# Top-2 mixture of gated recurrence mixers followed by a routed expert MLP

A Trainium2 kernel in raw Bass, and a series of changes to it. Each change is traced through the code, then its result is given.

The kernel walks over batches with `iterations`: a first run, a loop of two runs per trip, and `last`, which cuts the final batch into two chunks of 512 tokens. Each batch has `EVAC` = 48 products, which PE forms in the three banks of `ps_main` from high and low fp16 parts. The scalar engine evacuates them through Sigmoid and Tanh, and the vector and pool engines multiply, scan, weigh and add the pieces into `acc`. The previous batch's normalisation, routing and expert layer are interleaved with the current batch's pieces, and the sync engine issues the DMAs. Counting semaphores carry every dependence between engines and, through the linkers, chains within the vector engine, with thresholds derived from the batch, chunk and piece numbers.

## The inputs

The reference program's inputs, by name, type and shape:

~~~text
L0_attn_x: float32 [8, 1024, 256]
L0_attn_Wg: float32 [4, 256, 256]
L0_attn_bg: float32 [4, 256]
L0_attn_Wv: float32 [4, 256, 256]
L0_attn_bv: float32 [4, 256]
L0_attn_Wd: float32 [4, 256, 256]
L0_attn_bd: float32 [4, 256]
L0_attn_gate_W: float32 [256, 4]
L0_ffn_ln_g: float32 [256]
L0_ffn_ln_b: float32 [256]
L0_ffn_bn_g: float32 [256]
L0_ffn_bn_b: float32 [256]
L0_ffn_bn_mean: float32 [256]
L0_ffn_bn_var: float32 [256]
L0_ffn_Wr: float32 [256, 8]
L0_ffn_br: float32 [8]
L0_ffn_W_down: float32 [8, 256, 64]
L0_ffn_b_down: float32 [8, 64]
L0_ffn_W_up: float32 [8, 64, 256]
L0_ffn_b_up: float32 [8, 256]
~~~

## The kernel

This version passes the check below. Parts that the changes do not touch are left out, as marked.

~~~python
from collections import namedtuple
from contextlib import ExitStack
import concourse.bass as bass
from concourse import mybir
ALU = mybir.AluOpType
ACT = mybir.ActivationFunctionType
AX = mybir.AxisListType
F32 = mybir.dt.float32
F16 = mybir.dt.float16
I32 = mybir.dt.int32
P = 128
EPS = 1e-5
X_SCALE = 2.0 ** 11
W_SCALE = 2.0 ** 8
H_SCALE = 2.0 ** 6
Q_W = 1 / (X_SCALE * W_SCALE)
GATE, DECAY, VALUE = range(3)
KINDS = (GATE, DECAY, VALUE)
BANKS = 3
CHUNK = 512
Batch = namedtuple("Batch", "n par cut")
Piece = namedtuple("Piece", "q plane c")
def mixer_kernel(nc, x, Wg, bg, Wv, bv, Wd, bd, gate_W, ln_g, ln_b, bn_g, bn_b, bn_mean, bn_var,
                 Wr, br, W_down, b_down, W_up, b_up, out):
    B, S, D = x.shape
    M = Wg.shape[0]
    E, _, H = W_down.shape
    KT = D // P
    T = S // P
    C = S // CHUNK
    PLANES = M * KT
    EVAC = PLANES * 3 * C
    ADDS = PLANES - KT
    assert KT == 2 and T == 8 and C == 2 and M == 4 and 2 * H == P and EVAC % BANKS == 0
    assert B % 2 == 0 and B >= 4
    BIAS = {GATE: 0, VALUE: PLANES, DECAY: 2 * PLANES}
    LN_G, LN_B, BN_G, BN_B, BN_MEAN, BN_VAR = (3 * PLANES + KT * j for j in range(6))
    B_DOWN = BN_VAR + KT
    VECS = B_DOWN + E
    UP1 = KT * 2 * H
    UP2 = UP1 + D
    HB = UP2 + D
    EXPERT = HB + 2
    x_t = x.rearrange("b (t p) d -> b p t d", p=P)
    out_t = out.rearrange("b (t p) d -> b p t d", p=P)
    comb_dram = nc.dram_tensor("comb_dram", [2, M * S], F32, kind="Internal").ap()
    with ExitStack() as ctx:
        def sb(name, shape, dt=F32):
            return ctx.enter_context(nc.sbuf_tensor(name, shape, dt))
        def sem(name):
            return ctx.enter_context(nc.semaphore(name))
# ... lines 52 to 88 left out
            "p (e k) j -> p e k j", k=KT)
        up_stage = resid[:]
        up_bias_stage = acc[:, 1].rearrange("p a (e j) -> p (a e) j", j=D)
        stats = {k: sb("stats_" + k, [P, T, 6]) for k in "xaty"}
        moments = {k: sb("moments_" + k, [P, 5, T]) for k in "xaty"}
        root_in = {k: sb("root_in_" + k, [P, T]) for k in "xaty"}
        root = {k: sb("root_" + k, [P, T]) for k in "xaty"}
        mul_by = {k: sb("mul_by_" + k, [P, T]) for k in "xty"}
        mean = {k: sb("mean_" + k, [P, T]) for k in "xt"}
        add_y = sb("add_y", [P, T])
        shift_a = sb("shift_a", [P, T])
        logit = sb("logit", [P, T, M])
        beats = sb("beats", [P, 6, T])
        rank = sb("rank", [P, T, M])
        chosen = sb("chosen", [P, T, M])
        chosen_logit = sb("chosen_logit", [P, T, M])
        pair_sum = sb("pair_sum", [P, T])
        margin = sb("margin", [P, T, M])
        share = sb("share", [P, T, M])
# ... lines 108 to 115 left out
        ps_main = ctx.enter_context(nc.psum_tensor("ps_main", [P, BANKS, CHUNK], F32))
        ps_aux = ctx.enter_context(nc.psum_tensor("ps_aux", [P, 4, CHUNK], F32))
        ps_misc = ctx.enter_context(nc.psum_tensor("ps_misc", [P, CHUNK], F32))
# ... lines 119 to 146 left out
        xh_ready, xl_ready = sem("xh_ready"), sem("xl_ready")
        gates_done, mix_link, margin_ready = sem("gates_done"), sem("mix_link"), sem("margin_ready")
        share_ready, comb_ready, comb_turned = sem("share_ready"), sem("comb_ready"), sem("comb_turned")
        comb_copied, comb_saved = sem("comb_copied"), sem("comb_saved")
        comb_loaded = [sem(f"comb_loaded{m}") for m in range(M)]
        a_turned, a_link, a_root_in, a_root = sem("a_turned"), sem("a_link"), sem("a_root_in"), sem("a_root")
        t_free, t_ready, t_link = sem("t_free"), sem("t_ready"), sem("t_link")
        t_root_in, t_root, t_scaled, u_ready, u_turned = (
            sem("t_root_in"), sem("t_root"), sem("t_scaled"), sem("u_ready"), sem("u_turned"))
        uh_ready, ul_ready = sem("uh_ready"), sem("ul_ready")
        route_link, z_ready, route_done = sem("route_link"), sem("z_ready"), sem("route_done")
        delta_ready, sig_ready, index_ready = sem("delta_ready"), sem("sig_ready"), sem("index_ready")
        index_seen, expert_loaded = sem("index_seen"), sem("expert_loaded")
        down_done, hp_ready = sem("down_done"), sem("hp_ready")
        h_ready, hh_ready = sem("h_ready"), sem("hh_ready")
        up_in_ready, up_done = sem("up_in_ready"), sem("up_done")
        y_link, y_root_in, y_root, out_link = sem("y_link"), sem("y_root_in"), sem("y_root"), sem("out_link")
        y_scaled = sem("y_scaled")
        y_used, y_normed = sem("y_used"), sem("y_normed")
        out_ready, out_stored = sem("out_ready"), sem("out_stored")
        MIX_LINKS, ROUTE_LINKS, STAT_LINKS, OUT_LINKS = 12, 12, 4, 2
        def iterations(eng, run, last):
            def turn(j, r):
                return Batch(2 * j + r, r % 2, False)
            run(turn(0, 0), turn(0, 1), None)
            with eng.Fori(0, B // 2 - 1) as j:
                for r in (1, 2):
                    run(turn(j, r), turn(j, r + 1), turn(j, r - 1))
            last(Batch(B - 1, 1, True), turn(0, B - 2))
        def chunk(c):
            return slice(c * CHUNK, (c + 1) * CHUNK)
        def tile(t):
            return slice(t * P, (t + 1) * P)
        def chunks(c):
            return range(C) if c is None else (c,)
        def tokens(c):
            return slice(0, S) if c is None else chunk(c)
        def tiles(c):
            return range(T) if c is None else range(c * T // C, (c + 1) * T // C)
        def span(c):
            return slice(tiles(c)[0], tiles(c)[-1] + 1)
        def units(c):
            return C if c is None else 1
        def done(b, c=None):
            return C * b.n + (C if c is None else c + 1)
        def pieces(b):
            if b.cut:
                return [Piece(PLANES * c + p, p, c) for c in range(C) for p in range(PLANES)]
            return [Piece(p, p, None) for p in range(PLANES)]
        def banks(b):
            return [(pc, c, kind) for pc in pieces(b) for c in chunks(pc.c) for kind in KINDS]
        def banks_before(pc):
            return 3 * pc.q * (C if pc.c is None else 1)
        def adds_before(pc):
            return ADDS * (pc.c or 0) + max(pc.plane - KT, 0)
        y_rows = x_in[:, 0]
        def staged(buf, pc, c):
            return buf[:, pc.q % 2, tokens(c) if pc.c is None else chunk(pc.q // 2 % 2)]
        def states(pc):
            return hid[:, pc.q % 4, tokens(None) if pc.c is None else chunk(pc.q // 4 % 2)]
        def t_rows(b):
            return x_in[:, b.par] if b.cut else resid
        block = ctx.enter_context(nc.Block())
        @block.sync
        def _(sp):
            def load_x(b):
                for c in range(C):
                    sp.dma_start(x_in[:, b.par, span(c)],
                                 x_t[bass.ds(b.n, 1), :, span(c)].rearrange("a p t d -> p (a t) d")
                                 ).then_inc(x_loaded[c], 16)
            def load_mixer(m):
                for kind, w in ((GATE, Wg), (DECAY, Wd), (VALUE, Wv)):
                    sp.dma_start(w_stage[:, m % 2, kind], w[m].rearrange("(k p) e -> p k e", p=P)
                                 ).then_inc(w_loaded[m][kind], 16)
            def load_comb(nx, m):
                sp.dma_start(comb_all[:, m, :],
                             comb_dram[nx.par, m * S:(m + 1) * S].rearrange("(a s) -> a s", a=1)
                             .broadcast_to([P, S])).then_inc(comb_loaded[m], 16)
            def save_comb(nx):
                sp.wait_ge(comb_copied, nx.n + 1)
                sp.dma_start(comb_dram[nx.par].rearrange("(r p) -> r p", p=P), comb_rows[:]
                             ).then_inc(comb_saved, 16)
                sp.wait_ge(comb_saved, 16 * nx.n + 16)
# ... lines 230 to 233 left out
                sp.dma_start(expert[:].bitcast(I32),
                             experts[:].bitcast(I32)[:, bass.ds(e, 1), :].rearrange("p a c -> p (a c)")
                             ).then_inc(expert_loaded, 16)
            def store(pv):
                sp.wait_ge(out_ready, done(pv))
                sp.dma_start(out_t[bass.ds(pv.n, 1)].rearrange("a p t d -> p (a t) d"), resid[:]
                             ).then_inc(out_stored, 16)
            first = Batch(0, 0, False)
            sp.sem_inc(t_free, 1)
            load_x(first)
            row = 0
            for v in (bg, bv, bd):
                sp.dma_start(vec_rows[row:row + PLANES, :], v.rearrange("m (k p) -> (m k) p", p=P)
                             ).then_inc(vecs_loaded, 16)
                row += PLANES
            for v in (ln_g, ln_b, bn_g, bn_b, bn_mean, bn_var):
                sp.dma_start(vec_rows[row:row + KT, :], v.rearrange("(k p) -> k p", p=P)
                             ).then_inc(vecs_loaded, 16)
                row += KT
            for a in range(2):
                sp.dma_start(vec_rows[row:row + E, a * H:(a + 1) * H], b_down).then_inc(vecs_loaded, 16)
            load_mixer(0)
            sp.dma_start(gw_stage[:], gate_W.rearrange("(k p) m -> p k m", p=P)).then_inc(gw_loaded, 16)
            load_mixer(1)
            sp.dma_start(wr[:], Wr.rearrange("(k p) e -> p k e", p=P)).then_inc(misc_loaded, 16)
            sp.dma_start(br_all[:], br.rearrange("(a e) -> a e", a=1).broadcast_to([P, E])).then_inc(misc_loaded, 16)
            for k in range(KT):
                for a in range(2):
                    sp.dma_start(down_stage[:, :, k, a * H:(a + 1) * H],
                                 W_down[:, k * P:(k + 1) * P, :].rearrange("e p h -> p e h")
                                 ).then_inc(experts_loaded, 16)
# ... lines 265 to 277 left out
            def run(bt, nx, pv):
                if pv:
                    sp.wait_ge(t_ready, done(pv))
                load_x(nx)
                if pv:
# ... lines 283 to 294 left out
            def last(bt, pv):
                load_expert(pv)
                load_expert(bt)
                store(pv)
                for c in range(C):
                    sp.wait_ge(out_ready, done(bt, c))
                    sp.dma_start(out_t[bt.n, :, span(c)], t_rows(bt)[:, span(c)]).then_inc(out_stored, 16)
                sp.wait_ge(out_stored, 16 * (B + C - 1))
            iterations(sp, run, last)
        @block.gpsimd
        def _(pool):
# ... lines 306 to 313 left out
            for e in range(E):
                pool.memset(order8[:, e:e + 1], float(E - e)).then_inc(pool_consts, 1)
            def power(key, ready, rooted, b, c=None):
                pool.wait_ge(ready, done(b, c))
                pool.tensor_tensor(root[key][:, span(c)], root_in[key][:, span(c)], neg_half[:, span(c)],
                                   ALU.pow).then_inc(rooted, units(c))
            pool.wait_ge(pool_consts, 2 + M + E)
            for c in range(C):
                power("x", x_root_in, x_root, Batch(0, 0, False), c)
            def bn_power():
                pool.wait_ge(bn_root_in, 1)
                pool.tensor_tensor(small[:, 1], small[:, 0], neg_half[:, 0:KT], ALU.pow).then_inc(bn_root, 1)
            def multiply(bt, pc):
                pool.wait_ge(main_read, EVAC * bt.n + banks_before(pc) + 3 * len(chunks(pc.c)))
                v = staged(value_s, pc, pc.c)
                pool.tensor_tensor(v, staged(gate_s, pc, pc.c), v, ALU.mult).then_inc(input_ready, 1)
            def add(bt, pc):
                pool.wait_ge(weighed, PLANES * bt.n + pc.q + 1)
                if pc.plane >= 2 * KT:
                    pool.wait_ge(summed, ADDS * bt.n + adds_before(pc) - KT + 1)
                a = acc[:, bt.par, pc.plane % KT, tokens(pc.c)]
                pool.tensor_tensor(a, a, states(pc), ALU.add).then_inc(summed, 1)
# ... lines 336 to 354 left out
            def last(bt, pv):
                pcs = pieces(bt)
                add(pv, pieces(pv)[-1])
                for pc in pcs[:-1]:
                    if pc.q == 2:
                        power("a", a_root_in, a_root, pv)
                    multiply(bt, pc)
                    if pc.q == 3:
                        power("t", t_root_in, t_root, pv)
                    if pc.q == 14:
                        power("a", a_root_in, a_root, bt, 0)
                    if pc.q >= 2 and pcs[pc.q - 1].plane >= KT:
                        add(bt, pcs[pc.q - 1])
                    if pc.q == 11:
                        power("y", y_root_in, y_root, pv)
                add(bt, pcs[-2])
                power("t", t_root_in, t_root, bt, 0)
                power("a", a_root_in, a_root, bt, 1)
                power("t", t_root_in, t_root, bt, 1)
                for c in range(C):
                    power("y", y_root_in, y_root, bt, c)
            iterations(pool, run, last)
        @block.scalar
        def _(act):
            first = Batch(0, 0, False)
            def mixer_high(m):
                for kind in KINDS:
                    act.wait_ge(w_loaded[m][kind], 16)
                    act.activation(w_hi[:, 3 * m + kind], w_stage[:, m % 2, kind], ACT.Copy, scale=W_SCALE
                                   ).then_inc(w_hi_ready, 1)
            def high_x(nx, c=None):
                act.wait_ge(x_turned, done(nx, c if nx is first else None))
                for cc in chunks(c):
                    for k in range(KT):
                        act.activation(xh[:, nx.par, k, chunk(cc)], ps_aux[:, KT * cc + k], ACT.Copy
                                       ).then_inc(xh_ready, 1)
            def shares(nx):
                act.wait_ge(margin_ready, nx.n + 1)
                act.activation(share[:], margin[:], ACT.Sigmoid).then_inc(share_ready, 1)
            def evacuate(bt, i, bank, first):
                pc, c, kind = bank
                m, half = divmod(pc.plane, KT)
                col = BIAS[kind] + KT * m + half
                fresh = i - banks_before(pc) < 3
                behind = 3 if bt.cut and pc.q >= 2 else 1
                if fresh and not (first and pc.q < 2) and not (bt.cut and pc.q in (2, 3)):
                    if kind == GATE:
                        act.wait_ge(input_ready, PLANES * bt.n + pc.q - behind)
                    if kind == DECAY:
                        act.wait_ge(scanned, PLANES * bt.n + pc.q - behind)
                buf = {GATE: gate_s, DECAY: decay_s, VALUE: value_s}[kind]
                act.wait_ge(main_filled, EVAC * bt.n + i + 1)
                act.activation(staged(buf, pc, c), ps_main[:, i % BANKS],
                               ACT.Tanh if kind == VALUE else ACT.Sigmoid,
                               bias=vecs[:, col:col + 1], scale=Q_W).then_inc(main_read, 1)
                if kind == VALUE and c == chunks(pc.c)[-1]:
                    act.wait_ge(main_read, EVAC * bt.n + i)
                    d = staged(decay_s, pc, pc.c)
                    act.activation(d, d, ACT.Copy, bias=0.001, scale=0.998).then_inc(decay_ready, 1)
            def high_u(pv, c=None):
                act.wait_ge(u_turned, done(pv, c if pv.cut else None))
                for cc in chunks(c):
                    for k in range(KT):
                        act.activation(uh[:, k, chunk(cc)], ps_aux[:, KT * cc + k], ACT.Copy,
                                       accum_out=u_sums[:, k, cc:cc + 1]).then_inc(uh_ready, 1)
            def router_sigmoids(pv):
                act.wait_ge(delta_ready, pv.n + 1)
                act.activation(r8[:, 1], r8[:, 0], ACT.Sigmoid)
                act.activation(r8[:, 2], r8[:, 0], ACT.Sigmoid, scale=-1.0).then_inc(sig_ready, 1)
            def hidden_part(pv, c):
                act.wait_ge(down_done, done(pv, c))
                act.activation(h32[H:P, chunk(c)], ps_aux[H:P, 2 + c], ACT.Identity,
                               bias=expert[H:P, HB:HB + 2].bitcast(F32), scale=Q_W * H_SCALE).then_inc(hp_ready, 1)
            def high_h(pv, c):
                act.wait_ge(h_ready, done(pv, c))
                act.activation(up_in1[0:H, chunk(c)], h32[0:H, chunk(c)], ACT.Relu).then_inc(hh_ready, 1)
# ... lines 431 to 434 left out
            act.wait_ge(gw_loaded, 16)
            act.activation(gw[:, :, 0], gw_stage[:], ACT.Copy, scale=W_SCALE).then_inc(gw_hi_ready, 1)
            high_x(first, 1)
            act.wait_ge(vecs_ready, 1)
# ... lines 439 to 458 left out
            def scale_rows(ts):
                for t in ts:
                    act.activation(y_rows[:, t], ps_tok[:, t], ACT.Identity, bias=add_y[:, t:t + 1],
                                   scale=mul_by["y"][:, t:t + 1]).then_inc(y_normed, 1)
            def last(bt, pv):
                for i, bank in enumerate(banks(bt)):
# ... lines 465 to 467 left out
                    if i in (23, 24):
                        high_u(pv, i - 23)
                    if i == 27:
                        router_sigmoids(pv)
                    if i in (34, 35):
                        hidden_part(pv, i - 34)
                    if i in (36, 37):
                        high_h(pv, i - 36)
                    evacuate(bt, i, bank, False)
                for c in range(C):
                    high_u(bt, c)
                router_sigmoids(bt)
                for c in range(C):
                    hidden_part(bt, c)
                for c in range(C):
                    high_h(bt, c)
                for c in range(C):
                    act.wait_ge(y_scaled, B + c)
                    scale_rows(tiles(c))
            iterations(act, run, last)
        @block.vector
        def _(dve):
            def linker(sem_, base, unit=1):
                count = [0]
# ... lines 492 to 496 left out
            def chunk_linker(sem_, links, b, c):
                return linker(sem_, C * links * b.n + links * (c or 0), units(c))
            def moments_of(key, rows, link, c=None):
# ... lines 500 to 508 left out
                link(dve.scalar_tensor_tensor(mom[:, 4], mom[:, 3], D / 4, mom[:, 1], ALU.mult, ALU.add))
            def low_matrix(m, kind):
                dve.wait_ge(w_hi_ready, 3 * m + kind + 1)
                dve.scalar_tensor_tensor(w_lo[:, 3 * m + kind], w_stage[:, m % 2, kind], W_SCALE,
                                         w_hi[:, 3 * m + kind], ALU.mult, ALU.subtract).then_inc(w_lo_ready, 1)
            def mixer_low(m):
                for kind in KINDS:
                    low_matrix(m, kind)
            def x_moments(nx, c=None):
                for cc in chunks(c):
                    dve.wait_ge(x_loaded[cc], 16 * nx.n + 16)
                moments_of("x", lambda t: x_in[:, nx.par, t], chunk_linker(x_link, STAT_LINKS, nx, c), c)
                dve.tensor_scalar(root_in["x"][:, span(c)], moments["x"][:, 4, span(c)], 1 / D, EPS,
                                  ALU.mult, ALU.add).then_inc(x_root_in, units(c))
            def normalise(key, rows, root_ready, scaled, ready, b, c=None):
                dve.wait_ge(root_ready, done(b, c))
                s = span(c)
                dve.tensor_scalar(mul_by[key][:, s], root[key][:, s], X_SCALE, None, ALU.mult)
                dve.tensor_scalar(mean[key][:, s], moments[key][:, 0, s], 0.5, None, ALU.mult
                                  ).then_inc(scaled, units(c))
                dve.wait_ge(scaled, done(b, c))
                for t in tiles(c):
                    ins = dve.tensor_scalar(normed[:, t], rows[:, t], mean[key][:, t:t + 1],
                                            mul_by[key][:, t:t + 1], ALU.subtract, ALU.mult)
                ins.then_inc(ready, units(c))
            def normalise_x(nx, c=None):
                normalise("x", x_in[:, nx.par], x_root, x_scaled, x_normed, nx, c)
            def normalise_t(pv, c=None):
                normalise("t", t_rows(pv), t_root, t_scaled, u_ready, pv, c)
            def low_x(nx, c=None):
                for cc in chunks(c):
                    for k in range(KT):
                        dve.wait_ge(xh_ready, KT * C * nx.n + KT * cc + k + 1)
                        dve.tensor_tensor(xl[:, nx.par, k, chunk(cc)], ps_aux[:, KT * cc + k],
                                          xh[:, nx.par, k, chunk(cc)], ALU.subtract).then_inc(xl_ready, 1)
            def rank_mixers(nx):
                link = linker(mix_link, MIX_LINKS * nx.n)
                dve.wait_ge(gates_done, nx.n + 1)
                link(dve.tensor_scalar(logit[:], ps_gates[:, :, 0], Q_W, None, ALU.mult))
# ... lines 548 to 568 left out
            def weights_of(nx):
                dve.wait_ge(share_ready, nx.n + 1)
                dve.tensor_tensor(comb[:].rearrange("p m t -> p t m"), share[:], chosen[:], ALU.mult
                                  ).then_inc(comb_ready, 1)
            def copy_weights(nx, first):
                dve.wait_ge(comb_turned, nx.n + 1)
                if not first:
                    dve.wait_ge(comb_saved, 16 * nx.n)
                dve.tensor_copy(comb_rows[:], ps_comb).then_inc(comb_copied, 1)
            def scan(bt, pc, first):
                dve.wait_ge(decay_ready, PLANES * bt.n + pc.q + 1)
                dve.wait_ge(input_ready, PLANES * bt.n + pc.q + 1)
# ... lines 581 to 604 left out
            def multiply(bt, pc):
                dve.wait_ge(main_read, EVAC * bt.n + banks_before(pc) + 3)
                v = staged(value_s, pc, pc.c)
                dve.tensor_tensor(v, staged(gate_s, pc, pc.c), v, ALU.mult).then_inc(input_ready, 1)
            def add(bt, pc):
                dve.wait_ge(weighed, PLANES * bt.n + pc.q + 1)
                dve.wait_ge(summed, ADDS * bt.n + adds_before(pc))
                a = acc[:, bt.par, pc.plane % KT, tokens(pc.c)]
                dve.tensor_tensor(a, a, states(pc), ALU.add).then_inc(summed, 1)
            def a_moments(pv, c=None):
                dve.wait_ge(a_turned, done(pv, c))
                moments_of("a", lambda t: ps_tok[:, t], chunk_linker(a_link, STAT_LINKS, pv, c), c)
                dve.tensor_scalar(root_in["a"][:, span(c)], moments["a"][:, 4, span(c)], 1 / D, EPS,
                                  ALU.mult, ALU.add).then_inc(a_root_in, units(c))
            def residual(pv, c=None):
                dve.wait_ge(a_root, done(pv, c))
                if not pv.cut:
                    dve.wait_ge(t_free, pv.n + 1)
                s = span(c)
                dve.scalar_tensor_tensor(shift_a[:, s], moments["a"][:, 0, s], 0.5, root["a"][:, s],
                                         ALU.mult, ALU.mult)
                for t in tiles(c):
                    ins = dve.scalar_tensor_tensor(t_rows(pv)[:, t], ps_tok[:, t], root["a"][:, t:t + 1],
                                                   x_in[:, pv.par, t], ALU.mult, ALU.add)
                ins.then_inc(t_ready, units(c))
            def t_moments(pv, c=None):
                dve.wait_ge(t_ready, done(pv, c))
                moments_of("t", lambda t: t_rows(pv)[:, t], chunk_linker(t_link, STAT_LINKS, pv, c), c)
                dve.tensor_scalar(root_in["t"][:, span(c)], moments["t"][:, 4, span(c)], (1.0 + EPS) / D, EPS * EPS,
                                  ALU.mult, ALU.add).then_inc(t_root_in, units(c))
            def low_u(pv, c=None):
                for cc in chunks(c):
                    for k in range(KT):
                        dve.wait_ge(uh_ready, KT * C * pv.n + KT * cc + k + 1)
                        dve.tensor_tensor(ul[:, k, chunk(cc)], ps_aux[:, KT * cc + k], uh[:, k, chunk(cc)],
                                          ALU.subtract).then_inc(ul_ready, 1)
            def route_in(pv):
                link = linker(route_link, ROUTE_LINKS * pv.n)
                dve.wait_ge(uh_ready, KT * C * (pv.n + 1))
                link(dve.tensor_tensor(z_mean[:, 0], u_sums[:, :, 0], u_sums[:, :, 1], ALU.add))
                link(dve.tensor_tensor(z_mean[:, 1], z_mean[:, 0], route_mul[:], ALU.mult))
                link(dve.tensor_tensor(z_mean[:, 2], z_mean[:, 1], route_add[:], ALU.add))
                for k in range(KT):
                    ins = dve.tensor_scalar(z_all[:, k], ones[:], z_mean[:, 2, k:k + 1], None, ALU.mult)
                ins.then_inc(z_ready, 1)
            def route_logits(pv):
                link = linker(route_link, ROUTE_LINKS * pv.n + 3)
                dve.wait_ge(route_done, pv.n + 1)
                link(dve.tensor_tensor(r8[:, 3], ps_route, br_all[:], ALU.add))
                link(dve.tensor_reduce(r1[:, 0:1], r8[:, 3], AX.X, ALU.max))
                dve.tensor_scalar(r8[:, 0], r8[:, 3], r1[:, 0:1], None, ALU.subtract).then_inc(delta_ready, 1)
# ... lines 656 to 669 left out
            def join_h(pv, c):
                dve.wait_ge(hp_ready, done(pv, c))
                dve.scalar_tensor_tensor(h32[0:H, chunk(c)], ps_aux[0:H, 2 + c], Q_W * H_SCALE, h32[H:P, chunk(c)],
                                         ALU.mult, ALU.add).then_inc(h_ready, 1)
            def low_h(pv, c=None):
                for cc in chunks(c):
                    dve.wait_ge(hh_ready, done(pv, cc))
                dve.tensor_copy(up_in2[0:H, tokens(c)], up_in1[0:H, tokens(c)])
                dve.scalar_tensor_tensor(up_in1[H:P, tokens(c)], h32[0:H, tokens(c)], 0.0, up_in1[0:H, tokens(c)],
                                         ALU.max, ALU.subtract).then_inc(up_in_ready, units(c))
            def y_moments(pv, c=None):
                dve.wait_ge(up_done, done(pv, c))
                if c != 1:
                    dve.scalar_tensor_tensor(r1[:, 6:7], r1[:, 5:6], 1 / D, r1[:, 5:6], ALU.mult, ALU.mult)
                moments_of("y", lambda t: ps_tok[:, t], chunk_linker(y_link, STAT_LINKS, pv, c), c)
                dve.tensor_scalar(root_in["y"][:, span(c)], moments["y"][:, 4, span(c)], r1[:, 6:7], EPS,
                                  ALU.mult, ALU.add).then_inc(y_root_in, units(c))
            def scale_y(pv, c=None):
                link = chunk_linker(out_link, OUT_LINKS, pv, c)
                s = span(c)
                dve.wait_ge(y_root, done(pv, c))
                link(dve.tensor_scalar(mul_by["y"][:, s], root["y"][:, s], r1[:, 5:6], None, ALU.mult))
                link(dve.scalar_tensor_tensor(add_y[:, s], moments["y"][:, 0, s], -0.5, mul_by["y"][:, s],
                                              ALU.mult, ALU.mult))
                dve.tensor_tensor(add_y[:, s], add_y[:, s], shift_a[:, s], ALU.subtract).then_inc(y_scaled, 1)
# ... lines 695 to 705 left out
            def finish_late(b, c):
                rows = t_rows(b)
                for t in tiles(c):
                    dve.wait_ge(y_normed, T * b.cut + t + 1)
                    ins = dve.tensor_tensor(rows[:, t], y_rows[:, t], rows[:, t], ALU.add)
                ins.then_inc(out_ready, units(c))
            first = Batch(0, 0, False)
            dve.memset(up_in2[H:P, :], 0.0)
            dve.memset(experts[H:P, :, UP2:HB], 0.0).then_inc(rows_zero, 1)
            for c in range(C):
                x_moments(first, c)
            normalise_x(first, 0)
            low_matrix(0, GATE)
            normalise_x(first, 1)
            low_x(first, 0)
            low_matrix(0, DECAY)
            dve.wait_ge(vecs_turned, 1)
            dve.tensor_copy(vecs[:], ps_vecs).then_inc(vecs_ready, 1)
            low_matrix(0, VALUE)
            low_x(first, 1)
            dve.wait_ge(rows_zero, 1)
            for row in (64, 96):
                dve.memset(up_in2[row:row + 1, :], H_SCALE).then_inc(consts, 1)
            dve.wait_ge(gw_hi_ready, 1)
            dve.scalar_tensor_tensor(gw[:, :, 1], gw_stage[:], W_SCALE, gw[:, :, 0], ALU.mult, ALU.subtract
                                     ).then_inc(gw_lo_ready, 1)
            dve.wait_ge(pool_consts, 2 + M + E)
            def prepare_router(link):
                dve.wait_ge(vecs_ready, 1)
                v = {k: vecs[:, c:c + KT] for k, c in (("g", LN_G), ("b", LN_B), ("bg", BN_G), ("bb", BN_B),
                                                       ("mean", BN_MEAN), ("var", BN_VAR))}
                dve.tensor_scalar(small[:, 0], v["var"], EPS, None, ALU.add).then_inc(bn_root_in, 1)
                dve.wait_ge(bn_root, 1)
                link(dve.tensor_tensor(small[:, 2], small[:, 1], v["bg"], ALU.mult))
                link(dve.tensor_tensor(small[:, 3], v["b"], v["mean"], ALU.subtract))
                link(dve.tensor_tensor(small[:, 4], small[:, 3], small[:, 2], ALU.mult))
                link(dve.tensor_tensor(route_add[:], small[:, 4], v["bb"], ALU.add))
                link(dve.scalar_tensor_tensor(route_mul[:], small[:, 2], 1 / (X_SCALE * S), v["g"], ALU.mult, ALU.mult))
# ... lines 744 to 759 left out
            def prepare_biases(link):
# ... lines 761 to 771 left out
                dve.tensor_scalar(experts[:, :, HB:HB + 2].bitcast(F32).rearrange("p e a -> p (e a)"), r8[:, 0],
                                  H_SCALE, None, ALU.mult).then_inc(experts_ready, 1)
            def piece(b, pc, first=False):
                scan(b, pc, first)
                weigh(b, pc)
            def run(bt, nx, pv):
                pcs = pieces(bt)
                if pv:
                    a_moments(pv)
                else:
                    prep = linker(prep_link, 0)
                    mixer_low(1)
                    rank_mixers(bt)
                    weights_of(bt)
                    prepare_router(prep)
                    copy_weights(bt, True)
                    mixer_low(2)
                piece(bt, pcs[0], pv is None)
                if pv:
                    residual(pv)
                    t_moments(pv)
                else:
                    prepare_down(prep, 0)
                    mixer_low(3)
                piece(bt, pcs[1], pv is None)
# ... lines 797 to 800 left out
                if pv:
                    route_in(pv)
                    low_u(pv)
                    dve.wait_ge(u_turned, done(pv))
                else:
                    dve.wait_ge(x_turned, C)
# ... lines 807 to 838 left out
            def last(bt, pv):
# ... lines 840 to 855 left out
                for q in (8, 9):
                    piece(bt, pcs[q])
                for c in range(C):
                    join_h(pv, c)
                low_h(pv)
                piece(bt, pcs[10])
                y_moments(pv)
                piece(bt, pcs[11])
                scale_y(pv)
                for q in (12, 13):
                    piece(bt, pcs[q])
                a_moments(bt, 0)
                piece(bt, pcs[14])
                residual(bt, 0)
                multiply(bt, pcs[15])
                piece(bt, pcs[15])
                add(bt, pcs[15])
                t_moments(bt, 0)
                a_moments(bt, 1)
                normalise_t(bt, 0)
                residual(bt, 1)
                t_moments(bt, 1)
                low_u(bt, 0)
                normalise_t(bt, 1)
                route_in(bt)
                low_u(bt, 1)
                route_logits(bt)
                route_pick(bt)
                finish_late(pv, None)
                for c in range(C):
                    join_h(bt, c)
                for c in range(C):
                    low_h(bt, c)
                for c in range(C):
                    y_moments(bt, c)
                for c in range(C):
                    scale_y(bt, c)
                for c in range(C):
                    finish_late(bt, c)
            iterations(dve, run, last)
        @block.tensor
        def _(pe):
            def turn_rows(ready, c):
                for cc in chunks(c):
                    for k in range(KT):
                        for t in tiles(cc):
                            ins = pe.transpose(ps_aux[:, KT * cc + k, tile(t % (T // C))],
                                               normed[:, t, k * P:(k + 1) * P], ident[:])
                ins.then_inc(ready, units(c))
            def turn_x(nx, c=None):
                pe.wait_ge(x_normed, done(nx, c))
                turn_rows(x_turned, c)
            def gates(nx):
# ... lines 909 to 919 left out
            def turn_weights(nx):
                pe.wait_ge(comb_ready, nx.n + 1)
                pe.transpose(ps_comb, comb[:].rearrange("p m t -> p (m t)"), ident[:]).then_inc(comb_turned, 1)
            def product(bt, i, bank, first):
                pc, c, kind = bank
                m, half = divmod(pc.plane, KT)
                if pc.plane == 0 and kind == GATE:
                    pe.wait_ge(xh_ready, KT * C * bt.n + KT * (c + 1))
                    pe.wait_ge(xl_ready, KT * C * bt.n + KT * (c + 1))
                if first and half == 0 and c == 0:
                    pe.wait_ge(w_hi_ready, 3 * m + kind + 1)
                    pe.wait_ge(w_lo_ready, 3 * m + kind + 1)
                if not (first and i < BANKS):
                    pe.wait_ge(main_read, EVAC * bt.n + i - BANKS + 1)
                n = 0
                for k in range(KT):
                    for w, v in ((w_hi, xh), (w_lo, xh), (w_hi, xl)):
                        ins = pe.matmul(ps_main[:, i % BANKS], w[:, 3 * m + kind, k, half * P:(half + 1) * P],
                                        v[:, bt.par, k, chunk(c)], start=(n == 0), stop=(n == 3 * KT - 1))
                        n += 1
                ins.then_inc(main_filled, 1)
            def turn_a(pv, c=None):
                pe.wait_ge(summed, ADDS * pv.n + ADDS * (1 + (c or 0)))
                for t in tiles(c):
                    for k in range(KT):
                        ins = pe.transpose(ps_tok[:, t, k * P:(k + 1) * P], acc[:, pv.par, k, tile(t)], ident[:])
                ins.then_inc(a_turned, units(c))
            def turn_u(pv, c=None):
                pe.wait_ge(u_ready, done(pv, c))
                turn_rows(u_turned, c)
            def route(pv):
                pe.wait_ge(z_ready, pv.n + 1)
                for k in range(KT):
                    ins = pe.matmul(ps_route, z_all[:, k], wr[:, k], start=(k == 0), stop=(k == KT - 1))
                ins.then_inc(route_done, 1)
            def down(pv):
                pe.wait_ge(expert_loaded, 16 * pv.n + 16)
                pe.wait_ge(ul_ready, KT * C * (pv.n + 1))
                for c in range(C):
                    i = 0
                    for k in range(KT):
                        for v in (uh, ul):
                            ins = pe.matmul(ps_aux[:, 2 + c], expert[:, 2 * k * H:(2 * k + 2) * H],
                                            v[:, k, chunk(c)], start=(i == 0), stop=(i == 2 * KT - 1))
                            i += 1
                    ins.then_inc(down_done, 1)
            def up(pv, c=None):
                pe.wait_ge(up_in_ready, done(pv, c))
                for t in tiles(c):
                    pe.matmul(ps_tok[:, t], up_in1[:, tile(t)], expert[:, UP1:UP2], start=True, stop=False)
                    ins = pe.matmul(ps_tok[:, t], up_in2[:, tile(t)], expert[:, UP2:HB], start=False, stop=True)
                ins.then_inc(up_done, units(c))
            first = Batch(0, 0, False)
            pe.wait_ge(ident_ready, 1)
            pe.wait_ge(vecs_loaded, 16 * 11)
            pe.transpose(ps_vecs, vec_rows[:], ident[0:VECS, 0:VECS]).then_inc(vecs_turned, 1)
            turn_x(first, 0)
            def hidden_bias():
                pe.wait_ge(experts_loaded, 16 * 8)
                pe.wait_ge(misc_loaded, 32)
                pe.wait_ge(consts, 2)
                pe.wait_ge(comb_copied, 1)
                for e in range(E):
                    for k in range(KT):
                        ins = pe.matmul(ps_bias[:, e:e + 1], down_stage[:, e, k], vecs[:, LN_B + k:LN_B + k + 1],
                                        start=(k == 0), stop=(k == KT - 1))
                ins.then_inc(bias_turned, 1)
            def run(bt, nx, pv):
                for i, bank in enumerate(banks(bt)):
                    if not pv:
                        if i == 1:
                            turn_x(bt, 1)
                        if i == 4:
                            pe.wait_ge(vecs_ready, 1)
                            pe.wait_ge(gw_lo_ready, 1)
                            gates(bt)
                        if i == 10:
                            turn_weights(bt)
                        if i == 20:
                            hidden_bias()
                    if pv:
# ... lines 1001 to 1020 left out
            def last(bt, pv):
                for i, bank in enumerate(banks(bt)):
                    if i == 8:
                        turn_a(pv)
                    if i == 23:
                        turn_u(pv)
                    if i == 27:
                        route(pv)
                    if i == 35:
                        down(pv)
                    if i == 40:
                        up(pv)
                    if i == 46:
                        pe.wait_ge(y_normed, T // C)
                        turn_a(bt, 0)
                    product(bt, i, bank, False)
                pe.wait_ge(y_normed, T)
                turn_a(bt, 1)
                turn_u(bt, 0)
                turn_u(bt, 1)
                route(bt)
                down(bt)
# ... lines 1043 to 1045 left out
_INS = ["L0_attn_x", "L0_attn_Wg", "L0_attn_bg", "L0_attn_Wv", "L0_attn_bv", "L0_attn_Wd", "L0_attn_bd",
# ... lines 1047 to 1049 left out
def kernel(**inputs):
# ... lines 1051 to 1055 left out
    for name in _INS:
        a = np.ascontiguousarray(inputs[name])
        arrays[f"in_{name}"] = a
        args.append(nc.dram_tensor(f"in_{name}", a.shape, mybir.dt.from_np(a.dtype), kind="ExternalInput").ap())
    shape = inputs["L0_attn_x"].shape
    args.append(nc.dram_tensor("out", shape, F32, kind="ExternalOutput").ap())
# ... lines 1062 to 1065 left out
~~~

## The check

Each version is built for the chip and then run in the instruction-level simulator with its race detector on. The run must end, and the outputs must be finite and agree with the reference within bounds. A version can fail by a data race (a PSUM bank conflict among them), a semaphore race, a deadlock, NaN or inf, wrong values, a read of memory that it has not written, or a refusal by the build. The simulator fills memory that was never written with NaN and refuses most reads of bytes that still belong to an earlier tile.

## Change 1, to the kernel above

~~~diff
--- before.py
+++ after.py
@@ -95,6 +95,7 @@
         root = {k: sb("root_" + k, [P, T]) for k in "xaty"}
         mul_by = {k: sb("mul_by_" + k, [P, T]) for k in "xty"}
         mean = {k: sb("mean_" + k, [P, T]) for k in "xt"}
+        shift_t = sb("shift_t", [P, T])
         add_y = sb("add_y", [P, T])
         shift_a = sb("shift_a", [P, T])
         logit = sb("logit", [P, T, M])
@@ -153,6 +154,7 @@
         t_free, t_ready, t_link = sem("t_free"), sem("t_ready"), sem("t_link")
         t_root_in, t_root, t_scaled, u_ready, u_turned = (
             sem("t_root_in"), sem("t_root"), sem("t_scaled"), sem("u_ready"), sem("u_turned"))
+        t_factor = sem("t_factor")
         uh_ready, ul_ready = sem("uh_ready"), sem("ul_ready")
         route_link, z_ready, route_done = sem("route_link"), sem("z_ready"), sem("route_done")
         delta_ready, sig_ready, index_ready = sem("delta_ready"), sem("sig_ready"), sem("index_ready")
@@ -474,12 +476,16 @@
                     if i in (36, 37):
                         high_h(pv, i - 36)
                     evacuate(bt, i, bank, False)
+                act.wait_ge(t_scaled, done(bt, 0))
+                for t in tiles(0):
+                    ins = act.activation(normed[:, t], t_rows(bt)[:, t], ACT.Identity, bias=shift_t[:, t:t + 1],
+                                         scale=mul_by["t"][:, t:t + 1])
+                ins.then_inc(u_ready, 1)
                 for c in range(C):
                     high_u(bt, c)
                 router_sigmoids(bt)
                 for c in range(C):
                     hidden_part(bt, c)
-                for c in range(C):
                     high_h(bt, c)
                 for c in range(C):
                     act.wait_ge(y_scaled, B + c)
@@ -535,6 +541,13 @@
                 normalise("x", x_in[:, nx.par], x_root, x_scaled, x_normed, nx, c)
             def normalise_t(pv, c=None):
                 normalise("t", t_rows(pv), t_root, t_scaled, u_ready, pv, c)
+            def scale_t(b, c):
+                dve.wait_ge(t_root, done(b, c))
+                s = span(c)
+                dve.tensor_scalar(mul_by["t"][:, s], root["t"][:, s], X_SCALE, None, ALU.mult).then_inc(t_factor, 1)
+                dve.wait_ge(t_factor, 1)
+                dve.scalar_tensor_tensor(shift_t[:, s], moments["t"][:, 0, s], -0.5, mul_by["t"][:, s],
+                                         ALU.mult, ALU.mult).then_inc(t_scaled, units(c))
             def low_x(nx, c=None):
                 for cc in chunks(c):
                     for k in range(KT):
@@ -712,12 +725,12 @@
             first = Batch(0, 0, False)
             dve.memset(up_in2[H:P, :], 0.0)
             dve.memset(experts[H:P, :, UP2:HB], 0.0).then_inc(rows_zero, 1)
-            for c in range(C):
-                x_moments(first, c)
+            x_moments(first, 0)
             normalise_x(first, 0)
+            x_moments(first, 1)
             low_matrix(0, GATE)
+            low_x(first, 0)
             normalise_x(first, 1)
-            low_x(first, 0)
             low_matrix(0, DECAY)
             dve.wait_ge(vecs_turned, 1)
             dve.tensor_copy(vecs[:], ps_vecs).then_inc(vecs_ready, 1)
@@ -862,21 +875,20 @@
                 y_moments(pv)
                 piece(bt, pcs[11])
                 scale_y(pv)
-                for q in (12, 13):
+                for q in (12, 13, 14):
                     piece(bt, pcs[q])
                 a_moments(bt, 0)
-                piece(bt, pcs[14])
-                residual(bt, 0)
                 multiply(bt, pcs[15])
                 piece(bt, pcs[15])
                 add(bt, pcs[15])
+                residual(bt, 0)
+                a_moments(bt, 1)
                 t_moments(bt, 0)
-                a_moments(bt, 1)
-                normalise_t(bt, 0)
                 residual(bt, 1)
+                scale_t(bt, 0)
                 t_moments(bt, 1)
+                normalise_t(bt, 1)
                 low_u(bt, 0)
-                normalise_t(bt, 1)
                 route_in(bt)
                 low_u(bt, 1)
                 route_logits(bt)
@@ -884,7 +896,6 @@
                 finish_late(pv, None)
                 for c in range(C):
                     join_h(bt, c)
-                for c in range(C):
                     low_h(bt, c)
                 for c in range(C):
                     y_moments(bt, c)
@@ -1030,7 +1041,7 @@
                         down(pv)
                     if i == 40:
                         up(pv)
-                    if i == 46:
+                    if i == 47:
                         pe.wait_ge(y_normed, T // C)
                         turn_a(bt, 0)
                     product(bt, i, bank, False)
~~~

In the last batch the scalar engine normalises chunk 0 of t using the new shift_t, and vector work in prologue and tail is reordered. Two things are to be checked: whether u_ready at turn_u(bt, 0)'s threshold implies that chunk 0 of normed is written, and whether the new order of a_moments, residual and t_moments agrees with the order of the pool's power calls.

Write n for `bt.n`. Two instructions of the tail add to `u_ready`. The scalar engine writes `normed` for chunk 0 and its last activation adds 1. The vector engine writes chunk 1 in `normalise_t(bt, 1)` and adds `units(1)` = 1. Earlier batches leave 2n, and `turn_u(bt, 0)` waits for 2n + 1. After `scale_t(bt, 0)` releases the scalar engine, the vector engine goes on through `t_moments(bt, 1)` to `normalise_t(bt, 1)`, which waits for `t_root` and for `t_scaled`, raised by the vector engine itself. Neither wait involves the scalar engine's activations. Either increment can therefore be the one that reaches 2n + 1, and PE may transpose chunk 0 of `normed` before it is written.

The pool's order is `a` chunk 0, `t` chunk 0, `a` chunk 1, `t` chunk 1. The vector engine supplies `a_moments(bt, 0)`, `t_moments(bt, 0)` and `a_moments(bt, 1)` before `residual(bt, 1)` waits for `a_root` of 2n + 2, and `t_moments(bt, 1)` follows. That order closes no circle. The fault is the shared count of `u_ready`.

Verdict: it fails with a semaphore race.

Result: the version failed with a semaphore race.

~~~text
SemaphoreRace: DVE (I-3070) increments semaphore 172:u_ready from 15 to 16 and is not ordered after PE (I-5293)'s wait for it >= 15, which can be met by Activation (I-1584) (incremented it to 15) and also by this update: on hardware the wait may pass after either.
~~~

## Change 2, to the kernel above

~~~diff
--- before.py
+++ after.py
@@ -209,15 +209,20 @@
         block = ctx.enter_context(nc.Block())
         @block.sync
         def _(sp):
+            def load_x_chunk(b, c):
+                sp.dma_start(x_in[:, b.par, span(c)],
+                             x_t[bass.ds(b.n, 1), :, span(c)].rearrange("a p t d -> p (a t) d")
+                             ).then_inc(x_loaded[c], 16)
             def load_x(b):
                 for c in range(C):
-                    sp.dma_start(x_in[:, b.par, span(c)],
-                                 x_t[bass.ds(b.n, 1), :, span(c)].rearrange("a p t d -> p (a t) d")
-                                 ).then_inc(x_loaded[c], 16)
+                    load_x_chunk(b, c)
+            def load_matrix(m, kind):
+                w = {GATE: Wg, DECAY: Wd, VALUE: Wv}[kind]
+                sp.dma_start(w_stage[:, m % 2, kind], w[m].rearrange("(k p) e -> p k e", p=P)
+                             ).then_inc(w_loaded[m][kind], 16)
             def load_mixer(m):
-                for kind, w in ((GATE, Wg), (DECAY, Wd), (VALUE, Wv)):
-                    sp.dma_start(w_stage[:, m % 2, kind], w[m].rearrange("(k p) e -> p k e", p=P)
-                                 ).then_inc(w_loaded[m][kind], 16)
+                for kind in KINDS:
+                    load_matrix(m, kind)
             def load_comb(nx, m):
                 sp.dma_start(comb_all[:, m, :],
                              comb_dram[nx.par, m * S:(m + 1) * S].rearrange("(a s) -> a s", a=1)
@@ -240,7 +245,11 @@
                              ).then_inc(out_stored, 16)
             first = Batch(0, 0, False)
             sp.sem_inc(t_free, 1)
-            load_x(first)
+            load_x_chunk(first, 0)
+            load_matrix(0, GATE)
+            load_x_chunk(first, 1)
+            load_matrix(0, DECAY)
+            load_matrix(0, VALUE)
             row = 0
             for v in (bg, bv, bd):
                 sp.dma_start(vec_rows[row:row + PLANES, :], v.rearrange("m (k p) -> (m k) p", p=P)
@@ -252,7 +261,6 @@
                 row += KT
             for a in range(2):
                 sp.dma_start(vec_rows[row:row + E, a * H:(a + 1) * H], b_down).then_inc(vecs_loaded, 16)
-            load_mixer(0)
             sp.dma_start(gw_stage[:], gate_W.rearrange("(k p) m -> p k m", p=P)).then_inc(gw_loaded, 16)
             load_mixer(1)
             sp.dma_start(wr[:], Wr.rearrange("(k p) e -> p k e", p=P)).then_inc(misc_loaded, 16)
~~~

The sync engine's first loads are split and reordered, so mixer 0's matrices interleave with the two chunks of x and precede the vector rows. Two things are to be checked: whether each x_loaded[c] and w_loaded[0][kind] still receives exactly one increment for its own transfer, and whether every consumer waits on its own semaphore rather than on the order of issue.

`load_x_chunk(first, 0)` and `load_x_chunk(first, 1)` each issue one DMA that adds 16 to `x_loaded[0]` or `x_loaded[1]`. `load_matrix(0, kind)` is called once for each of GATE, DECAY and VALUE, and the old `load_mixer(0)` is removed, so each `w_loaded[0][kind]` receives 16 once. The dictionary maps GATE to `Wg`, DECAY to `Wd` and VALUE to `Wv`, as the old tuple did. The destinations are separate slices: `x_in[:, 0, span(c)]` and `w_stage[:, 0, kind]`. Later calls of `load_x` still issue both chunks, so `x_loaded[cc]` still grows by 16 per batch.

The DMA page of the Trainium skill says that completion is not FIFO on an issuing queue, so issue order alone does not show that a load has landed. `x_moments` waits for `x_loaded[cc]` of 16 for its own chunk. `mixer_high` waits for `w_loaded[m][kind]` of 16 before it reads that matrix, and `low_matrix` reads the stage only after `w_hi_ready` of 3 * m + kind + 1. PE waits for `vecs_loaded` of 16 * 11, the full total of 3 + 6 + 2 vector loads. Each wait names its own transfers, whatever the order of issue.

Verdict: it passes the check.

Result: the version passed the check.

## Change 3, to the kernel above

~~~diff
--- before.py
+++ after.py
@@ -95,6 +95,7 @@
         root = {k: sb("root_" + k, [P, T]) for k in "xaty"}
         mul_by = {k: sb("mul_by_" + k, [P, T]) for k in "xty"}
         mean = {k: sb("mean_" + k, [P, T]) for k in "xt"}
+        shift_t = sb("shift_t", [P, T])
         add_y = sb("add_y", [P, T])
         shift_a = sb("shift_a", [P, T])
         logit = sb("logit", [P, T, M])
@@ -153,6 +154,7 @@
         t_free, t_ready, t_link = sem("t_free"), sem("t_ready"), sem("t_link")
         t_root_in, t_root, t_scaled, u_ready, u_turned = (
             sem("t_root_in"), sem("t_root"), sem("t_scaled"), sem("u_ready"), sem("u_turned"))
+        t_factor = sem("t_factor")
         uh_ready, ul_ready = sem("uh_ready"), sem("ul_ready")
         route_link, z_ready, route_done = sem("route_link"), sem("z_ready"), sem("route_done")
         delta_ready, sig_ready, index_ready = sem("delta_ready"), sem("sig_ready"), sem("index_ready")
@@ -368,9 +370,10 @@
                     if pc.q == 11:
                         power("y", y_root_in, y_root, pv)
                 add(bt, pcs[-2])
-                power("t", t_root_in, t_root, bt, 0)
-                power("a", a_root_in, a_root, bt, 1)
-                power("t", t_root_in, t_root, bt, 1)
+                for c in range(C):
+                    power("a", a_root_in, a_root, bt, c)
+                for c in range(C):
+                    power("t", t_root_in, t_root, bt, c)
                 for c in range(C):
                     power("y", y_root_in, y_root, bt, c)
             iterations(pool, run, last)
@@ -474,12 +477,16 @@
                     if i in (36, 37):
                         high_h(pv, i - 36)
                     evacuate(bt, i, bank, False)
+                act.wait_ge(t_scaled, done(bt, 0))
+                for t in tiles(0):
+                    ins = act.activation(normed[:, t], t_rows(bt)[:, t], ACT.Identity, bias=shift_t[:, t:t + 1],
+                                         scale=mul_by["t"][:, t:t + 1])
+                ins.then_inc(u_ready, 1)
                 for c in range(C):
                     high_u(bt, c)
                 router_sigmoids(bt)
                 for c in range(C):
                     hidden_part(bt, c)
-                for c in range(C):
                     high_h(bt, c)
                 for c in range(C):
                     act.wait_ge(y_scaled, B + c)
@@ -535,6 +542,13 @@
                 normalise("x", x_in[:, nx.par], x_root, x_scaled, x_normed, nx, c)
             def normalise_t(pv, c=None):
                 normalise("t", t_rows(pv), t_root, t_scaled, u_ready, pv, c)
+            def scale_t(b, c):
+                dve.wait_ge(t_root, done(b, c))
+                s = span(c)
+                dve.tensor_scalar(mul_by["t"][:, s], root["t"][:, s], X_SCALE, None, ALU.mult).then_inc(t_factor, 1)
+                dve.wait_ge(t_factor, 1)
+                dve.scalar_tensor_tensor(shift_t[:, s], moments["t"][:, 0, s], -0.5, mul_by["t"][:, s],
+                                         ALU.mult, ALU.mult).then_inc(t_scaled, units(c))
             def low_x(nx, c=None):
                 for cc in chunks(c):
                     for k in range(KT):
@@ -712,12 +726,12 @@
             first = Batch(0, 0, False)
             dve.memset(up_in2[H:P, :], 0.0)
             dve.memset(experts[H:P, :, UP2:HB], 0.0).then_inc(rows_zero, 1)
-            for c in range(C):
-                x_moments(first, c)
+            x_moments(first, 0)
             normalise_x(first, 0)
+            x_moments(first, 1)
             low_matrix(0, GATE)
+            low_x(first, 0)
             normalise_x(first, 1)
-            low_x(first, 0)
             low_matrix(0, DECAY)
             dve.wait_ge(vecs_turned, 1)
             dve.tensor_copy(vecs[:], ps_vecs).then_inc(vecs_ready, 1)
@@ -862,21 +876,20 @@
                 y_moments(pv)
                 piece(bt, pcs[11])
                 scale_y(pv)
-                for q in (12, 13):
+                for q in (12, 13, 14):
                     piece(bt, pcs[q])
                 a_moments(bt, 0)
-                piece(bt, pcs[14])
-                residual(bt, 0)
                 multiply(bt, pcs[15])
                 piece(bt, pcs[15])
                 add(bt, pcs[15])
+                residual(bt, 0)
+                a_moments(bt, 1)
                 t_moments(bt, 0)
-                a_moments(bt, 1)
-                normalise_t(bt, 0)
                 residual(bt, 1)
+                scale_t(bt, 0)
                 t_moments(bt, 1)
+                normalise_t(bt, 1)
                 low_u(bt, 0)
-                normalise_t(bt, 1)
                 route_in(bt)
                 low_u(bt, 1)
                 route_logits(bt)
@@ -884,7 +897,6 @@
                 finish_late(pv, None)
                 for c in range(C):
                     join_h(bt, c)
-                for c in range(C):
                     low_h(bt, c)
                 for c in range(C):
                     y_moments(bt, c)
@@ -1030,7 +1042,7 @@
                         down(pv)
                     if i == 40:
                         up(pv)
-                    if i == 46:
+                    if i == 47:
                         pe.wait_ge(y_normed, T // C)
                         turn_a(bt, 0)
                     product(bt, i, bank, False)
~~~

Chunk 0 of the last batch's t normalisation moves to the scalar engine, the vector tail is reordered, and both power("a") calls for bt appear in a loop after the pool's pieces. Two things are to be checked: whether a_root at residual(bt, 1)'s threshold implies that chunk 1 of root["a"] is written, and whether u_ready at turn_u(bt, 0)'s threshold implies that chunk 0 of normed is.

Write n for `bt.n`. The pool keeps `if pc.q == 14:` with `power("a", a_root_in, a_root, bt, 0)`, and the new loop after `add(bt, pcs[-2])` calls it for c = 0 and 1. Chunk 0 is thus computed twice: both calls wait for `a_root_in` of 2n + 1 and both write `root["a"][:, 0:4]`. Between them stand the adds of pieces 13 and 14. The later add needs `weighed` from piece 14, which the vector engine finishes before `a_moments(bt, 0)`, and a `summed` count reached by the add of piece 12. Neither wait follows the first power. The GPSIMD page of the Trainium skill says that one Pool instruction's completion does not hold back the next, so the second write of `root_a` is unordered. Equal values make that overlap harmless on a chip, but `a_root` reaches 2n + 2 with chunk 1 unwritten, so `residual(bt, 1)` can read the earlier batch's root.

`u_ready` is a second fault: `normalise_t(bt, 1)` can meet `turn_u(bt, 0)`'s 2n + 1 before the scalar engine does. It comes later, because `power("t", ...)` for chunk 0 follows all these calls on the pool.

Verdict: it fails with a data race.

Result: the version failed with a data race.

~~~text
RaceCondition: Single-core race (core 0)
WRITE(root_a) without proper synchronization with prior op WRITE(root_a) which is Pool instruction #175, but this WRITE is only synchronized with Pool instructions through #174.
Prior Instruction I-636 :  PL TensorTensor wait:S[a_root_in]>=15 out=[dt.float32@root_a_set:[[8, 128], [1, 4]]] in=[dt.float32@root_in_a_set:[[8, 128], [1, 4]], dt.float32@neg_half_set:[[8, 128], [1, 4]]] op=AluOpType.pow  update:S[a_root]++1
Current Instruction I-644 :  PL TensorTensor wait:S[a_root_in]>=15 out=[dt.float32@root_a_set:[[8, 128], [1, 4]]] in=[dt.float32@root_in_a_set:[[8, 128], [1, 4]], dt.float32@neg_half_set:[[8, 128], [1, 4]]] op=AluOpType.pow  update:S[a_root]++1
~~~

## Change 4, to the kernel above

~~~diff
--- before.py
+++ after.py
@@ -95,6 +95,7 @@
         root = {k: sb("root_" + k, [P, T]) for k in "xaty"}
         mul_by = {k: sb("mul_by_" + k, [P, T]) for k in "xty"}
         mean = {k: sb("mean_" + k, [P, T]) for k in "xt"}
+        shift_t = sb("shift_t", [P, T])
         add_y = sb("add_y", [P, T])
         shift_a = sb("shift_a", [P, T])
         logit = sb("logit", [P, T, M])
@@ -153,6 +154,7 @@
         t_free, t_ready, t_link = sem("t_free"), sem("t_ready"), sem("t_link")
         t_root_in, t_root, t_scaled, u_ready, u_turned = (
             sem("t_root_in"), sem("t_root"), sem("t_scaled"), sem("u_ready"), sem("u_turned"))
+        t_factor, u_first_ready = sem("t_factor"), sem("u_first_ready")
         uh_ready, ul_ready = sem("uh_ready"), sem("ul_ready")
         route_link, z_ready, route_done = sem("route_link"), sem("z_ready"), sem("route_done")
         delta_ready, sig_ready, index_ready = sem("delta_ready"), sem("sig_ready"), sem("index_ready")
@@ -361,16 +363,15 @@
                     multiply(bt, pc)
                     if pc.q == 3:
                         power("t", t_root_in, t_root, pv)
-                    if pc.q == 14:
-                        power("a", a_root_in, a_root, bt, 0)
                     if pc.q >= 2 and pcs[pc.q - 1].plane >= KT:
                         add(bt, pcs[pc.q - 1])
                     if pc.q == 11:
                         power("y", y_root_in, y_root, pv)
                 add(bt, pcs[-2])
-                power("t", t_root_in, t_root, bt, 0)
-                power("a", a_root_in, a_root, bt, 1)
-                power("t", t_root_in, t_root, bt, 1)
+                for c in range(C):
+                    power("a", a_root_in, a_root, bt, c)
+                for c in range(C):
+                    power("t", t_root_in, t_root, bt, c)
                 for c in range(C):
                     power("y", y_root_in, y_root, bt, c)
             iterations(pool, run, last)
@@ -474,12 +475,16 @@
                     if i in (36, 37):
                         high_h(pv, i - 36)
                     evacuate(bt, i, bank, False)
+                act.wait_ge(t_scaled, done(bt, 0))
+                for t in tiles(0):
+                    ins = act.activation(normed[:, t], t_rows(bt)[:, t], ACT.Identity, bias=shift_t[:, t:t + 1],
+                                         scale=mul_by["t"][:, t:t + 1])
+                ins.then_inc(u_first_ready, 1)
                 for c in range(C):
                     high_u(bt, c)
                 router_sigmoids(bt)
                 for c in range(C):
                     hidden_part(bt, c)
-                for c in range(C):
                     high_h(bt, c)
                 for c in range(C):
                     act.wait_ge(y_scaled, B + c)
@@ -535,6 +540,13 @@
                 normalise("x", x_in[:, nx.par], x_root, x_scaled, x_normed, nx, c)
             def normalise_t(pv, c=None):
                 normalise("t", t_rows(pv), t_root, t_scaled, u_ready, pv, c)
+            def scale_t(b, c):
+                dve.wait_ge(t_root, done(b, c))
+                s = span(c)
+                dve.tensor_scalar(mul_by["t"][:, s], root["t"][:, s], X_SCALE, None, ALU.mult).then_inc(t_factor, 1)
+                dve.wait_ge(t_factor, 1)
+                dve.scalar_tensor_tensor(shift_t[:, s], moments["t"][:, 0, s], -0.5, mul_by["t"][:, s],
+                                         ALU.mult, ALU.mult).then_inc(t_scaled, units(c))
             def low_x(nx, c=None):
                 for cc in chunks(c):
                     for k in range(KT):
@@ -712,12 +724,12 @@
             first = Batch(0, 0, False)
             dve.memset(up_in2[H:P, :], 0.0)
             dve.memset(experts[H:P, :, UP2:HB], 0.0).then_inc(rows_zero, 1)
-            for c in range(C):
-                x_moments(first, c)
+            x_moments(first, 0)
             normalise_x(first, 0)
+            x_moments(first, 1)
             low_matrix(0, GATE)
+            low_x(first, 0)
             normalise_x(first, 1)
-            low_x(first, 0)
             low_matrix(0, DECAY)
             dve.wait_ge(vecs_turned, 1)
             dve.tensor_copy(vecs[:], ps_vecs).then_inc(vecs_ready, 1)
@@ -862,21 +874,21 @@
                 y_moments(pv)
                 piece(bt, pcs[11])
                 scale_y(pv)
-                for q in (12, 13):
+                for q in (12, 13, 14):
                     piece(bt, pcs[q])
                 a_moments(bt, 0)
-                piece(bt, pcs[14])
-                residual(bt, 0)
                 multiply(bt, pcs[15])
                 piece(bt, pcs[15])
                 add(bt, pcs[15])
+                a_moments(bt, 0)
+                a_moments(bt, 1)
+                residual(bt, 0)
                 t_moments(bt, 0)
-                a_moments(bt, 1)
-                normalise_t(bt, 0)
                 residual(bt, 1)
+                scale_t(bt, 0)
                 t_moments(bt, 1)
+                normalise_t(bt, 1)
                 low_u(bt, 0)
-                normalise_t(bt, 1)
                 route_in(bt)
                 low_u(bt, 1)
                 route_logits(bt)
@@ -884,7 +896,6 @@
                 finish_late(pv, None)
                 for c in range(C):
                     join_h(bt, c)
-                for c in range(C):
                     low_h(bt, c)
                 for c in range(C):
                     y_moments(bt, c)
@@ -945,7 +956,10 @@
                         ins = pe.transpose(ps_tok[:, t, k * P:(k + 1) * P], acc[:, pv.par, k, tile(t)], ident[:])
                 ins.then_inc(a_turned, units(c))
             def turn_u(pv, c=None):
-                pe.wait_ge(u_ready, done(pv, c))
+                if c == 0:
+                    pe.wait_ge(u_first_ready, 1)
+                else:
+                    pe.wait_ge(u_ready, C * pv.n + units(c))
                 turn_rows(u_turned, c)
             def route(pv):
                 pe.wait_ge(z_ready, pv.n + 1)
@@ -1030,7 +1044,7 @@
                         down(pv)
                     if i == 40:
                         up(pv)
-                    if i == 46:
+                    if i == 47:
                         pe.wait_ge(y_normed, T // C)
                         turn_a(bt, 0)
                     product(bt, i, bank, False)
~~~

The scalar engine normalises the last batch's chunk 0 of t under u_first_ready, the pool's power("a") calls for bt move after its pieces, and the vector tail is reordered. Two things are to be checked: whether turn_u's thresholds on u_first_ready and u_ready match their increments, and whether a_link and a_root_in counts identify the finished chunk across the tail's a_moments calls.

Write n for `bt.n`. The scalar engine's last activation adds 1 to `u_first_ready`, and only `turn_u(bt, 0)` waits for it. For a whole batch `u_ready` is awaited at `C * pv.n` + 2. For chunk 1 it is awaited at 2n + 1, which `normalise_t(bt, 1)` supplies on top of the earlier 2n. These thresholds match.

`chunk_linker` gives `a_moments` the base `C * links * b.n + links * (c or 0)`, with `STAT_LINKS` = 4: 8n for chunk 0 and 8n + 4 for chunk 1. The tail calls `a_moments(bt, 0)` after piece 14, again after `add(bt, pcs[15])`, and then `a_moments(bt, 1)`. The first call's links bring `a_link` to 8n + 4. The second starts from the same base, so its waits of 8n + 1 to 8n + 4 are already met. It rewrites `stats["a"]` and reads it with nothing ordering the read. The VectorE page of the Trainium skill says that the flush after a vector instruction does not make a same-engine read after write safe.

The repeated values are equal, but the damage spreads later: `a_link` reaches 8n + 8 and `a_root_in` 2n + 2 before chunk 1's statistics exist.

Verdict: it fails with a data race.

Result: the version failed with a data race.

~~~text
RaceCondition: Single-core race (core 0)
READ(stats_a) without proper synchronization with prior op WRITE(stats_a) which is DVE instruction #1310, but this READ is only synchronized with DVE instructions through #1308.
Prior Instruction I-3003 : DVE BNStats wait:S[a_turned]>=15 out=[dt.float32@stats_a_set:[[48, 128], [1, 6]]] in=[dt.float32@ps_aux_set:[[2048, 128], [1, 256]]] 
Current Instruction I-3008 : DVE TensorTensor wait:S[a_link]>=57 out=[dt.float32@moments_a_set:[[40, 128], [1, 4]]] in=[dt.float32@stats_a_set+1:[[48, 128], [6, 4]], dt.float32@stats_a_set+4:[[48, 128], [6, 4]]] op=AluOpType.add 
~~~
